# A change to a kernel

A Trainium2 kernel in Tile. Each change is traced through the code before it is run; then its result is given, and at the end why.

## The inputs

From the reference program:

~~~python
kernel_name = 'mk_adj_resnorm_d2_adj_512_871908'
def setup_inputs(seed: int = 0):
    np.random.seed(seed)
    _w = jnp.asarray
    def _rec_inputs():
        import jax
        import jax.numpy as jnp
        _gk = jax.random.key(seed)
        x = -0.001547 + 1.001 * jax.random.normal(jax.random.fold_in(_gk, 1), (128, 128, 512), jnp.float32)
        _a = jax.random.bernoulli(jax.random.fold_in(_gk, 2), 0.0625, (128, 128))
        _a = jnp.logical_or(_a, jnp.swapaxes(_a, -1, -2))
        _a = jnp.logical_or(_a, jnp.eye(128, dtype=bool))
        _af = _a.astype(jnp.float32)
        _af = _af * jax.random.uniform(jax.random.fold_in(_gk, 3), (128, 128), jnp.float32, 0.05, 0.237401)
        adj = _af
        return x, adj
    x, adj = _rec_inputs()
    def _L0_gnn_setup():
        import jax, jax.numpy as jnp
        import numpy as np
        key = jax.random.key(seed)
        k1, k2, k3, k4 = jax.random.split(key, 4)
        B, D, N = (4, 128, 512)
        scale = 1.0 / np.sqrt(2 * D)
        x = jax.random.normal(k1, (B, D, N), dtype=jnp.float32)
        W1 = jax.random.normal(k2, (D, D), dtype=jnp.float32) * scale
        W2 = jax.random.normal(k3, (D, D), dtype=jnp.float32) * scale
        b = jax.random.normal(k4, (D,), dtype=jnp.float32) * scale
        return {'x': x, 'W1': W1, 'W2': W2, 'b': b}
    _L0_gnn_all = _L0_gnn_setup()
    _L0_gnn_in = {k: v for k, v in _L0_gnn_all.items() if k in ('b', )}
    del _L0_gnn_all
    def _L1_gnn_setup():
        import jax, jax.numpy as jnp
        import numpy as np
        B, N, D, H = (16, 1025, 512, 8)
        LN_EPS = 1e-05
        def _make_mask(key, n):
            n_proto = n - 1
            adj = jax.random.bernoulli(key, 0.03, (n_proto, n_proto)).astype(jnp.float32)
            adj = jnp.clip(adj + adj.T + jnp.eye(n_proto, dtype=jnp.float32), 0.0, 1.0)
            mask = jnp.zeros((n, n), dtype=jnp.float32)
            mask = mask.at[0, :].set(1.0).at[:, 0].set(1.0)
            mask = mask.at[1:, 1:].set(adj)
            return mask
        key = jax.random.key(seed)
        ks = jax.random.split(key, 7)
        s = 1.0 / np.sqrt(D)
        return {'x': jax.random.normal(ks[0], (B, N, D), dtype=jnp.float32), 'w_qkv': jax.random.uniform(ks[1], (D, 3 * D), dtype=jnp.float32, minval=-s, maxval=s), 'w_proj': jax.random.uniform(ks[2], (D, D), dtype=jnp.float32, minval=-s, maxval=s), 'b_proj': jnp.zeros((D,), dtype=jnp.float32), 'ln_gamma': jnp.ones((D,), dtype=jnp.float32), 'ln_beta': jnp.zeros((D,), dtype=jnp.float32), 'attn_mask': _make_mask(ks[3], N)}
    _L1_gnn_all = _L1_gnn_setup()
    _L1_gnn_in = {k: v for k, v in _L1_gnn_all.items() if k in ('w_qkv', 'w_proj', 'b_proj', 'ln_gamma', 'ln_beta', )}
    del _L1_gnn_all
    return {
        "x": x,
        "adj": adj,
        "L0_gnn_b": _L0_gnn_in["b"],
        "L1_gnn_w_qkv": _L1_gnn_in["w_qkv"],
        "L1_gnn_w_proj": _L1_gnn_in["w_proj"],
        "L1_gnn_b_proj": _L1_gnn_in["b_proj"],
        "L1_gnn_ln_gamma": _L1_gnn_in["ln_gamma"],
        "L1_gnn_ln_beta": _L1_gnn_in["ln_beta"],
    }
~~~

## The kernel

This version passes the check below.

~~~python
from contextlib import ExitStack
import concourse.bass as bass
import concourse.tile as tile
from concourse import mybir
from concourse.masks import make_identity
from concourse._compat import with_exitstack
FP = mybir.dt.float32
FR = mybir.dt.float32r
I32 = mybir.dt.int32
AF = mybir.ActivationFunctionType
ALU = mybir.AluOpType
AX = mybir.AxisListType
H = 8
EPS = 1e-5
MASKED = -1e30
HIGH = -4096
HALF = 4096.0
@with_exitstack
def tile_adj_resnorm_d2(
    ctx: ExitStack,
    tc: tile.TileContext,
    x: bass.AP,
    adj: bass.AP,
    b0: bass.AP,
    w_qkv: bass.AP,
    w_proj: bass.AP,
    b_proj: bass.AP,
    ln_gamma: bass.AP,
    ln_beta: bass.AP,
    out: bass.AP,
):
    nc = tc.nc
    B, T, D = x.shape
    P = 128
    assert T == P and D == 512 and B % 4 == 0
    G = 4
    NG = B // G
    KC = D // P
    HD = D // H
    HP = H // 2
    scale = HD ** -0.5
    const = ctx.enter_context(tc.tile_pool(name="const", bufs=1))
    xpool = ctx.enter_context(tc.tile_pool(name="xpool", bufs=7))
    group = ctx.enter_context(tc.tile_pool(name="group", bufs=1))
    work = ctx.enter_context(tc.tile_pool(name="work", bufs=2))
    small = ctx.enter_context(tc.tile_pool(name="small", bufs=4))
    dram = ctx.enter_context(tc.tile_pool(name="dram", bufs=16, space=bass.MemoryType.DRAM))
    ps_1 = ctx.enter_context(tc.tile_pool(name="ps_1", bufs=4, space=bass.MemoryType.PSUM))
    ps_2 = ctx.enter_context(tc.tile_pool(name="ps_2", bufs=2, space=bass.MemoryType.PSUM))
    xs, x1s, rms, pa, mv0s, pts, hs, forms = {}, {}, {}, {}, {}, {}, {}, {}
    pps, qkTs, vs, pscs, es, ppts, eTs = {}, {}, {}, {}, {}, {}, {}
    pavs, oTs, xbs, pos, os, mv1s, norms = {}, {}, {}, {}, {}, {}, {}
    def load_x(b):
        xt = xpool.tile([P, D], FP, tag="xt", name=f"xt_{b}")
        nc.sync.dma_start(xt, x[b])
        xs[b] = xt
    adj_sb = const.tile([P, P], FP, name="adj_sb")
    nc.scalar.dma_start(adj_sb, adj)
    b0_sb = const.tile([P, 1], FP, name="b0_sb")
    nc.scalar.dma_start(b0_sb, b0.rearrange("(p o) -> p o", o=1))
    ident = const.tile([P, P], FP, name="ident")
    make_identity(nc, ident)
    adjT_ps = ps_1.tile([P, P], FP, tag="ps1", name="adjT_ps")
    nc.tensor.transpose(adjT_ps, adj_sb, ident)
    adjT = const.tile([P, P], FP, name="adjT")
    nc.vector.tensor_copy(adjT, adjT_ps)
    mask = const.tile([P, P], FP, name="mask")
    nc.vector.tensor_scalar(mask, adj_sb, 0.0, MASKED, op0=ALU.is_equal, op1=ALU.mult)
    mask_b = mask[:, None, :].to_broadcast([P, H, P])
    w_h = const.tile([P, KC, 3 * D], FR, name="w_h")
    w_l = const.tile([P, KC, 3 * D], FR, name="w_l")
    w_d = const.tile([P, KC, 3 * D], FR, name="w_d")
    raws = {}
    def part(c):
        if c < KC:
            return w_qkv[c * P : (c + 1) * P, 2 * D :], lambda w: w[:, c, 2 * D :]
        n, k = divmod(c - KC, 2)
        cs = slice(k * D + n * P, k * D + (n + 1) * P)
        return w_qkv[:, cs].rearrange("(c p) f -> p c f", p=P), lambda w: w[:, :, cs]
    def load_w(c):
        raws[c] = work.tile([P, D], FP, tag="o", bufs=5, name=f"wraw_{c}")
        src, _ = part(c)
        nc.sync.dma_start(raws[c] if c < KC else raws[c].rearrange("p (c f) -> p c f", c=KC), src)
    def split_w(c):
        dst = part(c)[1]
        shape = (lambda t: t) if c < KC else lambda t: t.rearrange("p (c f) -> p c f", c=KC)
        raw = raws.pop(c)
        wh = work.tile([P, D], FP, tag="xh", name=f"wh_{c}")
        nc.vector.tensor_scalar(wh.bitcast(I32), raw.bitcast(I32), HIGH, None, op0=ALU.bitwise_and)
        nc.scalar.copy(dst(w_h), shape(wh))
        nc.vector.tensor_tensor(raw, raw, wh, op=ALU.subtract)
        nc.scalar.activation(dst(w_l), shape(raw), AF.Copy, scale=HALF)
        nc.vector.scalar_tensor_tensor(
            dst(w_d), shape(wh), -1.0 / HALF, shape(raw), op0=ALU.mult, op1=ALU.add,
        )
    wproj_sb = const.tile([P, KC, D], FP, name="wproj_sb")
    def row(vec):
        return bass.AP(tensor=vec.tensor, offset=vec.offset, ap=[[0, P], [1, D]])
    bproj_sb = const.tile([P, D], FP, name="bproj_sb")
    gamma_sb = const.tile([P, D], FP, name="gamma_sb")
    mhalf = const.tile([P, G], FP, name="mhalf")
    nc.vector.memset(mhalf, -0.5)
    nc.scalar.activation(mhalf, mhalf, AF.Copy)
    def load_rest():
        nc.sync.dma_start(wproj_sb, w_proj.rearrange("(c p) f -> p c f", p=P))
        nc.sync.dma_start(bproj_sb, row(b_proj))
        nc.sync.dma_start(gamma_sb, row(ln_gamma))
    def norm_of(mv, n, name):
        ve = small.tile([P, n], FP, tag=f"ve{n}", name=f"ve_{name}")
        nc.gpsimd.tensor_scalar(ve, mv[:, :, 1], EPS, None, op0=ALU.add)
        r = small.tile([P, n], FP, tag=f"rstd{n}", name=f"rstd_{name}")
        nc.gpsimd.tensor_tensor(r, ve, mhalf[:, :n], op=ALU.pow)
        return r
    def shift_of(mv, r, n, name):
        nm = small.tile([P, n], FP, tag=f"nm{n}", name=f"nm_{name}")
        nc.gpsimd.tensor_scalar(nm, mv[:, :, 0], -1.0, None, op0=ALU.mult)
        nc.gpsimd.tensor_tensor(nm, nm, r, op=ALU.mult)
        return nm
    def stats(mv, src, name):
        st = small.tile([P, 6], FP, tag="bnst", name=f"st_{name}")
        nc.vector.bn_stats(st, src)
        nc.vector.bn_aggr(mv, st)
    def conv(b):
        g, i = divmod(b, G)
        if i == 0:
            rms[g] = small.tile([P, G], FP, tag="rm", name=f"rm_{g}")
        pa[b] = ps_1.tile([P, D], FP, tag="ps1", name=f"pa_{b}")
        nc.tensor.matmul(pa[b], adjT, xs[b], start=True, stop=True)
    def conv_max(b):
        g, i = divmod(b, G)
        nc.vector.tensor_reduce(rms[g][:, i : i + 1], pa.pop(b), AX.X, ALU.max)
    def relu_0(b, n):
        g, i = divmod(b, G)
        r = rms[g][:, i : i + n]
        nc.gpsimd.tensor_scalar(r, r, b0_sb, 0.0, op0=ALU.add, op1=ALU.max)
        if i == 0:
            mv0s[g] = small.tile([P, G, 2], FP, tag="mv0", name=f"mv0_{g}")
    def add_0(b):
        g, i = divmod(b, G)
        nc.scalar.activation(xs[b], xs[b], AF.Identity, bias=rms[g][:, i : i + 1])
    def stats_0(b):
        g, i = divmod(b, G)
        stats(mv0s[g][:, i, :], xs[b], f"0_{b}")
    def rstd_0(b, n):
        g, i = divmod(b, G)
        mv = mv0s[g][:, i : i + n, :]
        rstd = norm_of(mv, n, f"0_{b}")
        nm = shift_of(mv, rstd, n, f"0_{b}")
        for k in range(n):
            norms[b + k, 0] = rstd[:, k : k + 1], nm[:, k : k + 1]
    def norm_0(b):
        rstd, nm = norms.pop((b, 0))
        nc.scalar.activation(xs[b], xs[b], AF.Identity, bias=nm, scale=rstd)
    def keep_0(b):
        x1s[b] = dram.tile([P, D], FP, tag="x1", name=f"x1_{b}")
        nc.sync.dma_start(x1s[b], xs[b])
    def transpose_x(b):
        g, i = divmod(b, G)
        pts[b] = ps_1.tile([P, KC, P], FP, tag="ps1", name=f"ptx_{b}")
        xt = xs[b]
        for c in range(KC):
            nc.tensor.transpose(pts[b][:, c, :], xt[:, c * P : (c + 1) * P], ident)
    def split_x(b):
        g, i = divmod(b, G)
        if i == 0:
            forms[g] = [
                group.tile([P, KC, G, P], FR, tag=f"x{n}", name=f"x{n}_{g}") for n in "hld"
            ]
        fh, fl, fd = (f[:, :, i, :] for f in forms[g])
        pt = pts.pop(b)
        xh = work.tile([P, KC, P], FP, tag="xh", name=f"xh_{b}")
        nc.vector.tensor_scalar(xh.bitcast(I32), pt.bitcast(I32), HIGH, None, op0=ALU.bitwise_and)
        hs[b] = fh, xh
        nc.vector.tensor_tensor(fl, pt, xh, op=ALU.subtract)
        nc.vector.scalar_tensor_tensor(
            fd, fl.bitcast(FP), -HALF, xh, op0=ALU.mult, op1=ALU.add,
        )
    def split_high(b):
        nc.scalar.copy(*hs.pop(b))
    def product(key, two, terms):
        if two:
            pp = ps_2.tile([P, 2, D], FP, tag="ps2", name=f"pp_{key}")
            pm, pd = pp[:, 0, :], pp[:, 1, :]
        else:
            pm = ps_1.tile([P, D], FP, tag="ps1", name=f"pm_{key}")
            pd = ps_1.tile([P, D], FP, tag="ps1", name=f"pd_{key}")
        for kc in range(KC):
            h, l, _ = terms(kc)
            nc.tensor.matmul(pm, *h, start=(kc == 0), stop=False)
            nc.tensor.matmul(pm, *l, start=False, stop=(kc == KC - 1))
        for kc in range(KC):
            nc.tensor.matmul(pd, *terms(kc)[2], start=(kc == 0), stop=(kc == KC - 1))
        pps[key] = pm, pd
    def dense(g, j):
        parts = [*zip(forms[g], (w_h, w_l, w_d))]
        if j < G:
            product((g, j), j % 2 == 0, lambda kc: [(f[:, kc, j, :], w[:, kc, 2 * D :]) for f, w in parts])
            return
        c, k = divmod(j - G, 2)
        cs = slice(k * D + c * P, k * D + (c + 1) * P)
        product(
            (g, j), j % 2 == 0,
            lambda kc: [(w[:, kc, cs], f[:, kc].rearrange("p g t -> p (g t)")) for f, w in parts],
        )
    def dense_to(g, j):
        if g not in vs:
            vs[g] = group.tile([P, G, D], FP, tag="v", bufs=2, name=f"v_{g}")
            qkTs[g] = group.tile([P, 2 * KC, G, P], FP, tag="qkT", name=f"qkT_{g}")
        if j < G:
            return vs[g][:, j, :]
        c, k = divmod(j - G, 2)
        return qkTs[g][:, k * KC + c].rearrange("p g t -> p (g t)")
    def dense_main(g, j):
        nc.scalar.activation(dense_to(g, j), pps[g, j][0], AF.Copy, scale=1.0 + 1.0 / HALF)
    def dense_rest(g, j):
        dst = dense_to(g, j)
        nc.vector.tensor_tensor(dst, dst, pps.pop((g, j))[1], op=ALU.add)
    def scores(b):
        g, i = divmod(b, G)
        qkT = qkTs[g]
        pscs[b] = psc = ps_2.tile([P, 2, HP, P], FP, tag="ps2", name=f"psc_{b}")
        for hp in range(HP):
            for s in range(2):
                hs = slice(s * HD, (s + 1) * HD)
                nc.tensor.matmul(
                    psc[:, s, hp, :], qkT[hs, hp, i, :], qkT[hs, KC + hp, i, :],
                    start=True, stop=True,
                )
    def masked(b):
        e = work.tile([P, H, P], FP, tag="e", bufs=4, name=f"e_{b}")
        nc.vector.scalar_tensor_tensor(
            e, pscs.pop(b).rearrange("p s a m -> p (s a) m"), scale, mask_b,
            op0=ALU.mult, op1=ALU.add,
        )
        es[b] = e
    def row_max(b):
        nmax = small.tile([P, H], FP, tag="nmax", name=f"nmax_{b}")
        nc.vector.tensor_reduce(nmax, es[b], AX.X, ALU.max, negate=True)
        es[b] = es[b], nmax
    def exps(b):
        e, nmax = es[b]
        sums = small.tile([P, H], FP, tag="sums", name=f"sums_{b}")
        for j in range(H):
            nc.scalar.activation(
                e[:, j, :], e[:, j, :], AF.Exp, bias=nmax[:, j : j + 1],
                accum_out=sums[:, j : j + 1],
            )
        es[b] = e, sums
    def weights(b):
        e, sums = es[b]
        nc.vector.reciprocal(sums, sums)
        nc.vector.tensor_tensor(e, e, sums[:, :, None].to_broadcast([P, H, P]), op=ALU.mult)
    def transpose_e(b):
        e, _ = es.pop(b)
        ppts[b] = ps_2.tile([P, H, P], FP, tag="ps2", name=f"ppt_{b}")
        for j in range(H):
            nc.tensor.transpose(ppts[b][:, j, :], e[:, j, :], ident)
    def weights_T(b):
        eTs[b] = work.tile([P, H, P], FP, tag="eT", bufs=1, name=f"eT_{b}")
        nc.scalar.copy(eTs[b], ppts.pop(b))
    def attend(b):
        g, i = divmod(b, G)
        eT = eTs.pop(b)
        pavs[b] = ps_1.tile([P, HP, P], FP, tag="ps1", name=f"pav_{b}")
        for hp in range(HP):
            for s in range(2):
                h = 2 * hp + s
                nc.tensor.matmul(
                    pavs[b][s * HD : (s + 1) * HD, hp, :], vs[g][:, i, h * HD : (h + 1) * HD],
                    eT[:, s * HP + hp, :], start=True, stop=True,
                )
    def heads(b):
        oTs[b] = work.tile([P, HP, P], FP, tag="oT", name=f"oT_{b}")
        nc.scalar.copy(oTs[b], pavs.pop(b))
    def residual(b):
        xbs[b] = work.tile([P, D], FP, tag="xb", bufs=4, name=f"xb_{b}")
        nc.sync.dma_start(xbs[b], x1s.pop(b))
    def residual_beta(b):
        nc.gpsimd.dma_start(xbs[b], row(ln_beta), accum_op=ALU.add)
    def project(b):
        oT = oTs.pop(b)
        pos[b] = ps_1.tile([P, D], FP, tag="ps1", name=f"po_{b}")
        for c in range(KC):
            nc.tensor.matmul(
                pos[b], oT[:, c, :], wproj_sb[:, c, :], start=(c == 0), stop=(c == KC - 1),
            )
    def projected(b):
        os[b] = work.tile([P, D], FP, tag="o", bufs=5, name=f"o_{b}")
        nc.vector.tensor_tensor(os[b], pos.pop(b), bproj_sb, op=ALU.add)
        if b < B - G:
            nc.gpsimd.dma_start(xbs[b], os[b], accum_op=ALU.add)
    def stats_1(b):
        mv1s[b] = small.tile([P, 1, 2], FP, tag="mv1", name=f"mv1_{b}")
        stats(mv1s[b][:, 0, :], os[b], f"1_{b}")
        norms[b, 1] = norm_of(mv1s[b], 1, f"1_{b}")
    def norm_1(b):
        o = os[b]
        if b >= B - G:
            nc.vector.tensor_tensor(xbs[b], xbs[b], o, op=ALU.add)
        nc.vector.scalar_tensor_tensor(
            o, o, mv1s.pop(b)[:, 0, 0:1], gamma_sb, op0=ALU.subtract, op1=ALU.mult,
        )
        nc.vector.scalar_tensor_tensor(
            o, o, norms.pop((b, 1)), xbs.pop(b), op0=ALU.mult, op1=ALU.add,
        )
    def stats_2(b):
        mv = small.tile([P, 1, 2], FP, tag="mv2", name=f"mv2_{b}")
        stats(mv[:, 0, :], os[b], f"2_{b}")
        rstd = norm_of(mv, 1, f"2_{b}")
        norms[b, 2] = rstd, shift_of(mv, rstd, 1, f"2_{b}")
    def norm_2(b):
        o = os.pop(b)
        rstd, nm = norms.pop((b, 2))
        nc.scalar.activation(o, o, AF.Identity, bias=nm, scale=rstd)
        nc.sync.dma_start(out[b], o)
    plan = []
    def at(place, f, *a):
        plan.append((place, len(plan), f, a))
    CHUNK, DENSE, STEP = 2.8, 33.9, 7.85
    PERIOD = DENSE + G * STEP
    def normed(b, u, v, w, z):
        at(u, stats_1, b)
        at(v, norm_1, b)
        at(w, stats_2, b)
        at(z, norm_2, b)
    def attention(g, t, step):
        for i in range(G):
            u = t + step * i
            now, last, nxt, far = (
                (lambda place, f, *a, k=k: at(u + place, f, (g + k) * G + i, *a))
                if 0 <= g + k < NG else (lambda *a: None)
                for k in (0, -1, 1, 2)
            )
            back = 4.45 - step if i else 0.0
            last(back, transpose_e)
            last(back + 1.1, weights_T)
            now(1.4 if i else 2.3, scores)
            now(2.6 if i else 3.4, masked)
            now(3.5, row_max)
            now(6.3, exps)
            if g >= 0:
                nxt(2.5 if i else 1.0, transpose_x)
                nxt(3.0 if i else 1.5, split_x)
                nxt(4.6, split_high)
            if g >= 0:
                far(-20.0, load_x)
                far((1.3, 2.9, 2.9, 4.9)[i], conv)
                far((2.2, 3.8, 3.8, 5.8)[i], conv_max)
            last(3.5, attend)
            last(4.4, heads)
            last(5.4, project)
            last(8.8, projected)
            last(-12.0, residual)
            last(-8.0, residual_beta)
            if NG - 1 <= g:
                v = u + 8.9 if g == NG else u + 12.5 + 2.0 * i
                normed((g - 1) * G + i, v, v + 1.5, v + 3.1, v + (8.6 if g == NG else 5.6))
                now(10.0, weights)
    def dense_steps(g, js, t):
        for n, j in enumerate(js):
            u = t + CHUNK * n
            at(u, dense, g, j)
            at(u + 1.9, dense_main, g, j)
            at(u + CHUNK, dense_rest, g, j)
    def beside_dense(g, t):
        if g + 1 < NG:
            b = (g + 1) * G
            u = t if g else t + 19.5
            at(u - 1.0, relu_0, b, G)
            for i in range(G):
                at(u + 0.6 + 1.3 * i, add_0, b + i)
                at(u + 1.3 + 1.3 * i, stats_0, b + i)
            at(u + 6.5, rstd_0, b, G)
            for i in range(G):
                at(u + 9.0 + 1.0 * i, norm_0, b + i)
                at(u + 10.0 + 1.0 * i, keep_0, b + i)
        for i in range(G):
            if g > 0:
                at(t + 6.0 + 3.0 * i, weights, (g - 1) * G + i)
            if g > 1:
                u = t + (10.0 + 5.0 * i if g < NG - 1 else (4.0, 9.0, 14.0, 27.6)[i])
                normed((g - 2) * G + i, u, u + 2.0, u + 3.5, u + 6.0)
    for b in range(G):
        at(-20, load_x, b)
        u = -15 + 1.75 * b
        at(u, conv, b)
        at(u + 1.8, conv_max, b)
        at(u + 2.5, relu_0, b, 1)
        at(u + 2.9, add_0, b)
        at(u + 3.6, stats_0, b)
        at(u + 4.5, rstd_0, b, 1)
        at(u + 6.0, norm_0, b)
        at(u + 7.0, keep_0, b)
        at(u + 7.0, transpose_x, b)
        at(u + 8.2 + 0.7 * b, split_x, b)
        at(u + 8.9 + 0.7 * b, split_high, b)
        if b < 3:
            at(-16, load_x, G + b)
        else:
            at(2, load_x, G + b)
        at(11.1, conv, G + b)
        at(12 + b, conv_max, G + b)
    places = [-10.5, -8.9, -7.2, -4.9] + [5 + 3.0 * n for n in range(2 * KC)]
    for c, place in enumerate(places):
        at(places[c - 5] + 0.1 if c >= 5 else -19, load_w, c)
        at(place, split_w, c)
    at(places[-1], load_rest)
    for g in range(NG):
        t = PERIOD * g
        beside_dense(g, t)
        if g < NG - 1:
            dense_steps(g, range(3 * KC), t)
            attention(g, t + DENSE, STEP)
        else:
            dense_steps(g, range(G, 3 * KC), t)
            t += 2 * KC * CHUNK + 0.4
            attention(g, t, 6.6)
            t += G * 6.6
            dense_steps(g, range(G), t)
            attention(NG, t + G * CHUNK + 0.4, 5.6)
    def run(steps, engines):
        with tc.manual_schedule(engines=engines):
            for _, _, f, a in steps:
                f(*a)
    plan.sort(key=lambda p: p[:2])
    run([p for p in plan if p[0] < 0], None)
    run([p for p in plan if p[0] >= 0], {mybir.EngineType.PE, mybir.EngineType.Activation})
_INS = [
    "x", "adj", "L0_gnn_b", "L1_gnn_w_qkv", "L1_gnn_w_proj", "L1_gnn_b_proj",
    "L1_gnn_ln_gamma", "L1_gnn_ln_beta",
]
def kernel(**inputs):
    import numpy as _np
    import concourse.bacc as _bacc
    import concourse.tile as _tile
    from concourse.bass_utils import run_bass_kernel_spmd as _run
    nc = _bacc.Bacc("TRN2", target_bir_lowering=False, num_devices=1)
    arrays, args = {}, []
    for name in _INS:
        a = _np.ascontiguousarray(inputs[name])
        arrays[f"in_{name}_dram"] = a
        args.append(nc.dram_tensor(f"in_{name}_dram", a.shape, mybir.dt.from_np(a.dtype), kind="ExternalInput").ap())
    args.append(nc.dram_tensor("out_dram", inputs["x"].shape, FP, kind="ExternalOutput").ap())
    with _tile.TileContext(nc) as tc:
        tile_adj_resnorm_d2(tc, *args)
    r = _run(nc, [arrays], core_ids=[0])
    return r.results[0]["out_dram"]
~~~

## The check

Each version is built for the chip and then run in the instruction-level simulator with its race detector on. The run must end, and the outputs must be finite and agree with the reference within bounds. A version can fail by a data race, a semaphore race, a deadlock, NaN or inf, wrong values, a read of memory that it has not written, or a refusal by the build. The simulator fills memory that was never written with NaN and refuses most reads of bytes that still belong to an earlier tile. Tile gives a tile its slot at its first write; tiles of one tag take their slots in the order in which the code first writes them, while other ready work may be reordered; a deadlock over slots is found when the kernel is built.

## Change 1, to the kernel above

~~~diff
--- before.py
+++ after.py
@@ -40,21 +40,21 @@
     HP = H // 2
     scale = HD ** -0.5
     const = ctx.enter_context(tc.tile_pool(name="const", bufs=1))
-    xpool = ctx.enter_context(tc.tile_pool(name="xpool", bufs=7))
+    xpool = ctx.enter_context(tc.tile_pool(name="xpool", bufs=6))
     group = ctx.enter_context(tc.tile_pool(name="group", bufs=1))
     work = ctx.enter_context(tc.tile_pool(name="work", bufs=2))
     small = ctx.enter_context(tc.tile_pool(name="small", bufs=4))
     dram = ctx.enter_context(tc.tile_pool(name="dram", bufs=16, space=bass.MemoryType.DRAM))
     ps_1 = ctx.enter_context(tc.tile_pool(name="ps_1", bufs=4, space=bass.MemoryType.PSUM))
     ps_2 = ctx.enter_context(tc.tile_pool(name="ps_2", bufs=2, space=bass.MemoryType.PSUM))
-    xs, x1s, rms, pa, mv0s, pts, hs, forms = {}, {}, {}, {}, {}, {}, {}, {}
+    xs, x1s, rms, pa, mv0s, pts, hs = {}, {}, {}, {}, {}, {}, {}
     pps, qkTs, vs, pscs, es, ppts, eTs = {}, {}, {}, {}, {}, {}, {}
-    pavs, oTs, xbs, pos, os, mv1s, norms = {}, {}, {}, {}, {}, {}, {}
+    pavs, oTs, xbs, os, mv1s, norms = {}, {}, {}, {}, {}, {}
     def load_x(b):
         xt = xpool.tile([P, D], FP, tag="xt", name=f"xt_{b}")
         nc.sync.dma_start(xt, x[b])
         xs[b] = xt
-    adj_sb = const.tile([P, P], FP, name="adj_sb")
+    adj_sb = work.tile([P, D], FP, tag="xh", name="adj_sb")[:, :P]
     nc.scalar.dma_start(adj_sb, adj)
     b0_sb = const.tile([P, 1], FP, name="b0_sb")
     nc.scalar.dma_start(b0_sb, b0.rearrange("(p o) -> p o", o=1))
@@ -70,40 +70,47 @@
     w_h = const.tile([P, KC, 3 * D], FR, name="w_h")
     w_l = const.tile([P, KC, 3 * D], FR, name="w_l")
     w_d = const.tile([P, KC, 3 * D], FR, name="w_d")
+    p_h = const.tile([P, KC, D], FR, name="p_h")
+    p_l = const.tile([P, KC, D], FR, name="p_l")
+    p_d = const.tile([P, KC, D], FR, name="p_d")
+    qkv_forms, proj_forms = (w_h, w_l, w_d), (p_h, p_l, p_d)
     raws = {}
     def part(c):
         if c < KC:
-            return w_qkv[c * P : (c + 1) * P, 2 * D :], lambda w: w[:, c, 2 * D :]
+            return w_qkv[c * P : (c + 1) * P, 2 * D :], [w[:, c, 2 * D :] for w in qkv_forms]
+        if c >= 3 * KC:
+            c -= 3 * KC
+            return w_proj[c * P : (c + 1) * P, :], [w[:, c, :] for w in proj_forms]
         n, k = divmod(c - KC, 2)
         cs = slice(k * D + n * P, k * D + (n + 1) * P)
-        return w_qkv[:, cs].rearrange("(c p) f -> p c f", p=P), lambda w: w[:, :, cs]
+        return w_qkv[:, cs].rearrange("(c p) f -> p c f", p=P), [w[:, :, cs] for w in qkv_forms]
+    def shaped(c, t):
+        return t.rearrange("p (c f) -> p c f", c=KC) if KC <= c < 3 * KC else t
     def load_w(c):
-        raws[c] = work.tile([P, D], FP, tag="o", bufs=5, name=f"wraw_{c}")
-        src, _ = part(c)
-        nc.sync.dma_start(raws[c] if c < KC else raws[c].rearrange("p (c f) -> p c f", c=KC), src)
+        if c < 3 * KC:
+            raws[c] = work.tile([P, H * P], FP, tag="e", bufs=4, name=f"wraw_{c}")[:, :D]
+        else:
+            raws[c] = work.tile([P, D], FP, tag="o", bufs=4, name=f"wraw_{c}")
+        nc.sync.dma_start(shaped(c, raws[c]), part(c)[0])
     def split_w(c):
-        dst = part(c)[1]
-        shape = (lambda t: t) if c < KC else lambda t: t.rearrange("p (c f) -> p c f", c=KC)
+        _, (dst_h, dst_l, dst_d) = part(c)
         raw = raws.pop(c)
         wh = work.tile([P, D], FP, tag="xh", name=f"wh_{c}")
         nc.vector.tensor_scalar(wh.bitcast(I32), raw.bitcast(I32), HIGH, None, op0=ALU.bitwise_and)
-        nc.scalar.copy(dst(w_h), shape(wh))
+        nc.scalar.copy(dst_h, shaped(c, wh))
         nc.vector.tensor_tensor(raw, raw, wh, op=ALU.subtract)
-        nc.scalar.activation(dst(w_l), shape(raw), AF.Copy, scale=HALF)
+        nc.scalar.activation(dst_l, shaped(c, raw), AF.Copy, scale=HALF)
         nc.vector.scalar_tensor_tensor(
-            dst(w_d), shape(wh), -1.0 / HALF, shape(raw), op0=ALU.mult, op1=ALU.add,
-        )
-    wproj_sb = const.tile([P, KC, D], FP, name="wproj_sb")
+            dst_d, shaped(c, wh), -1.0 / HALF, shaped(c, raw), op0=ALU.mult, op1=ALU.add,
+        )
     def row(vec):
         return bass.AP(tensor=vec.tensor, offset=vec.offset, ap=[[0, P], [1, D]])
-    bproj_sb = const.tile([P, D], FP, name="bproj_sb")
     gamma_sb = const.tile([P, D], FP, name="gamma_sb")
     mhalf = const.tile([P, G], FP, name="mhalf")
     nc.vector.memset(mhalf, -0.5)
+    square = const.tile([P, D], mybir.dt.bfloat16, name="square")
     nc.scalar.activation(mhalf, mhalf, AF.Copy)
-    def load_rest():
-        nc.sync.dma_start(wproj_sb, w_proj.rearrange("(c p) f -> p c f", p=P))
-        nc.sync.dma_start(bproj_sb, row(b_proj))
+    def load_gamma():
         nc.sync.dma_start(gamma_sb, row(ln_gamma))
     def norm_of(mv, n, name):
         ve = small.tile([P, n], FP, tag=f"ve{n}", name=f"ve_{name}")
@@ -123,7 +130,7 @@
     def conv(b):
         g, i = divmod(b, G)
         if i == 0:
-            rms[g] = small.tile([P, G], FP, tag="rm", name=f"rm_{g}")
+            rms[g] = small.tile([P, G], FP, tag="rm", bufs=2, name=f"rm_{g}")
         pa[b] = ps_1.tile([P, D], FP, tag="ps1", name=f"pa_{b}")
         nc.tensor.matmul(pa[b], adjT, xs[b], start=True, stop=True)
     def conv_max(b):
@@ -133,21 +140,31 @@
         g, i = divmod(b, G)
         r = rms[g][:, i : i + n]
         nc.gpsimd.tensor_scalar(r, r, b0_sb, 0.0, op0=ALU.add, op1=ALU.max)
+    def add_0(b):
+        g, i = divmod(b, G)
         if i == 0:
-            mv0s[g] = small.tile([P, G, 2], FP, tag="mv0", name=f"mv0_{g}")
-    def add_0(b):
-        g, i = divmod(b, G)
-        nc.scalar.activation(xs[b], xs[b], AF.Identity, bias=rms[g][:, i : i + 1])
+            mv0s[g] = [small.tile([P, G], FP, tag=f"{n}0", bufs=2, name=f"{n}0_{g}") for n in ("sum", "ssq")]
+        nc.scalar.activation(
+            xs[b], xs[b], AF.Identity, bias=rms[g][:, i : i + 1], accum_out=mv0s[g][0][:, i : i + 1],
+        )
+    def mean_0(b, n):
+        g, i = divmod(b, G)
+        m = mv0s[g][0][:, i : i + n]
+        nc.gpsimd.tensor_scalar(m, m, -1.0 / D, None, op0=ALU.mult)
     def stats_0(b):
         g, i = divmod(b, G)
-        stats(mv0s[g][:, i, :], xs[b], f"0_{b}")
+        nc.scalar.activation(
+            square, xs[b], AF.Square, bias=mv0s[g][0][:, i : i + 1],
+            accum_out=mv0s[g][1][:, i : i + 1],
+        )
     def rstd_0(b, n):
         g, i = divmod(b, G)
-        mv = mv0s[g][:, i : i + n, :]
-        rstd = norm_of(mv, n, f"0_{b}")
-        nm = shift_of(mv, rstd, n, f"0_{b}")
+        nmean, ssq = (m[:, i : i + n] for m in mv0s[g])
+        nc.gpsimd.tensor_scalar(ssq, ssq, 1.0 / D, EPS, op0=ALU.mult, op1=ALU.add)
+        nc.gpsimd.tensor_tensor(ssq, ssq, mhalf[:, :n], op=ALU.pow)
+        nc.gpsimd.tensor_tensor(nmean, nmean, ssq, op=ALU.mult)
         for k in range(n):
-            norms[b + k, 0] = rstd[:, k : k + 1], nm[:, k : k + 1]
+            norms[b + k, 0] = ssq[:, k : k + 1], nmean[:, k : k + 1]
     def norm_0(b):
         rstd, nm = norms.pop((b, 0))
         nc.scalar.activation(xs[b], xs[b], AF.Identity, bias=nm, scale=rstd)
@@ -160,23 +177,20 @@
         xt = xs[b]
         for c in range(KC):
             nc.tensor.transpose(pts[b][:, c, :], xt[:, c * P : (c + 1) * P], ident)
-    def split_x(b):
-        g, i = divmod(b, G)
-        if i == 0:
-            forms[g] = [
-                group.tile([P, KC, G, P], FR, tag=f"x{n}", name=f"x{n}_{g}") for n in "hld"
-            ]
-        fh, fl, fd = (f[:, :, i, :] for f in forms[g])
-        pt = pts.pop(b)
-        xh = work.tile([P, KC, P], FP, tag="xh", name=f"xh_{b}")
-        nc.vector.tensor_scalar(xh.bitcast(I32), pt.bitcast(I32), HIGH, None, op0=ALU.bitwise_and)
-        hs[b] = fh, xh
-        nc.vector.tensor_tensor(fl, pt, xh, op=ALU.subtract)
+    x_forms = [group.tile([P, KC, G, P], FR, name=f"x_{n}") for n in "hld"]
+    def split(key, src, dsts):
+        fh, fl, fd = dsts
+        xh = work.tile([P, KC, P], FP, tag="xh", name=f"xh_{key}")
+        nc.vector.tensor_scalar(xh.bitcast(I32), src.bitcast(I32), HIGH, None, op0=ALU.bitwise_and)
+        hs[key] = fh, xh
+        nc.vector.tensor_tensor(fl, src, xh, op=ALU.subtract)
         nc.vector.scalar_tensor_tensor(
             fd, fl.bitcast(FP), -HALF, xh, op0=ALU.mult, op1=ALU.add,
         )
-    def split_high(b):
-        nc.scalar.copy(*hs.pop(b))
+    def split_x(b):
+        split(b, pts.pop(b), [f[:, :, b % G, :] for f in x_forms])
+    def split_high(key):
+        nc.scalar.copy(*hs.pop(key))
     def product(key, two, terms):
         if two:
             pp = ps_2.tile([P, 2, D], FP, tag="ps2", name=f"pp_{key}")
@@ -192,9 +206,9 @@
             nc.tensor.matmul(pd, *terms(kc)[2], start=(kc == 0), stop=(kc == KC - 1))
         pps[key] = pm, pd
     def dense(g, j):
-        parts = [*zip(forms[g], (w_h, w_l, w_d))]
+        parts = [*zip(x_forms, qkv_forms)]
         if j < G:
-            product((g, j), j % 2 == 0, lambda kc: [(f[:, kc, j, :], w[:, kc, 2 * D :]) for f, w in parts])
+            product((g, j), False, lambda kc: [(f[:, kc, j, :], w[:, kc, 2 * D :]) for f, w in parts])
             return
         c, k = divmod(j - G, 2)
         cs = slice(k * D + c * P, k * D + (c + 1) * P)
@@ -203,11 +217,12 @@
             lambda kc: [(w[:, kc, cs], f[:, kc].rearrange("p g t -> p (g t)")) for f, w in parts],
         )
     def dense_to(g, j):
-        if g not in vs:
-            vs[g] = group.tile([P, G, D], FP, tag="v", bufs=2, name=f"v_{g}")
+        if j < G:
+            if (g, j) not in vs:
+                vs[g, j] = group.tile([P, D], FP, tag="v", bufs=5, name=f"v_{g}_{j}")
+            return vs[g, j]
+        if g not in qkTs:
             qkTs[g] = group.tile([P, 2 * KC, G, P], FP, tag="qkT", name=f"qkT_{g}")
-        if j < G:
-            return vs[g][:, j, :]
         c, k = divmod(j - G, 2)
         return qkTs[g][:, k * KC + c].rearrange("p g t -> p (g t)")
     def dense_main(g, j):
@@ -260,33 +275,43 @@
         nc.scalar.copy(eTs[b], ppts.pop(b))
     def attend(b):
         g, i = divmod(b, G)
-        eT = eTs.pop(b)
+        eT, v = eTs.pop(b), vs.pop((g, i))
         pavs[b] = ps_1.tile([P, HP, P], FP, tag="ps1", name=f"pav_{b}")
         for hp in range(HP):
             for s in range(2):
                 h = 2 * hp + s
                 nc.tensor.matmul(
-                    pavs[b][s * HD : (s + 1) * HD, hp, :], vs[g][:, i, h * HD : (h + 1) * HD],
+                    pavs[b][s * HD : (s + 1) * HD, hp, :], v[:, h * HD : (h + 1) * HD],
                     eT[:, s * HP + hp, :], start=True, stop=True,
                 )
     def heads(b):
-        oTs[b] = work.tile([P, HP, P], FP, tag="oT", name=f"oT_{b}")
-        nc.scalar.copy(oTs[b], pavs.pop(b))
+        oTs[b] = [work.tile([P, HP, P], FR, tag=f"o{n}", bufs=1, name=f"o{n}_{b}") for n in "hld"]
+        split(("o", b), pavs.pop(b), oTs[b])
     def residual(b):
-        xbs[b] = work.tile([P, D], FP, tag="xb", bufs=4, name=f"xb_{b}")
+        xbs[b] = work.tile([P, D], FP, tag="xb", bufs=3, name=f"xb_{b}")
         nc.sync.dma_start(xbs[b], x1s.pop(b))
     def residual_beta(b):
         nc.gpsimd.dma_start(xbs[b], row(ln_beta), accum_op=ALU.add)
     def project(b):
-        oT = oTs.pop(b)
-        pos[b] = ps_1.tile([P, D], FP, tag="ps1", name=f"po_{b}")
-        for c in range(KC):
-            nc.tensor.matmul(
-                pos[b], oT[:, c, :], wproj_sb[:, c, :], start=(c == 0), stop=(c == KC - 1),
+        parts = [*zip(oTs.pop(b), proj_forms)]
+        product(("o", b), b % G != 0, lambda kc: [(f[:, kc, :], w[:, kc, :]) for f, w in parts])
+    def projected_main(b):
+        os[b] = work.tile([P, D], FP, tag="o", bufs=4, name=f"o_{b}")
+        if b < B - G:
+            nc.scalar.activation(os[b], pps["o", b][0], AF.Copy, scale=1.0 + 1.0 / HALF)
+        else:
+            nc.vector.scalar_tensor_tensor(
+                os[b], pps["o", b][0], 1.0 + 1.0 / HALF, xs["bias"], op0=ALU.mult, op1=ALU.add,
             )
-    def projected(b):
-        os[b] = work.tile([P, D], FP, tag="o", bufs=5, name=f"o_{b}")
-        nc.vector.tensor_tensor(os[b], pos.pop(b), bproj_sb, op=ALU.add)
+    def projected_rest(b):
+        nc.vector.tensor_tensor(os[b], os[b], pps.pop(("o", b))[1], op=ALU.add)
+    def bias(b):
+        if b < B - G:
+            nc.gpsimd.dma_start(os[b], row(b_proj), accum_op=ALU.add)
+    def load_bias():
+        xs["bias"] = xpool.tile([P, D], FP, tag="xt", name="bias")
+        nc.sync.dma_start(xs["bias"], row(b_proj))
+    def residual_o(b):
         if b < B - G:
             nc.gpsimd.dma_start(xbs[b], os[b], accum_op=ALU.add)
     def stats_1(b):
@@ -316,61 +341,75 @@
     plan = []
     def at(place, f, *a):
         plan.append((place, len(plan), f, a))
-    CHUNK, DENSE, STEP = 2.8, 33.9, 7.85
-    PERIOD = DENSE + G * STEP
+    CHUNK = 2.8
+    STARTS = [0.0, 7.3, 17.4, 27.5, 34.8]
+    DENSE = (2 * KC + 2) * CHUNK
+    PERIOD = DENSE + STARTS[-1]
     def normed(b, u, v, w, z):
+        at(u - 14.0, residual, b)
+        at(u - 10.0, residual_beta, b)
+        at(u - 4.0, residual_o, b)
         at(u, stats_1, b)
         at(v, norm_1, b)
         at(w, stats_2, b)
         at(z, norm_2, b)
-    def attention(g, t, step):
+    def projection(b, u):
+        at(u, project, b)
+        at(u + 1.9, projected_main, b)
+        at(u + 2.8, projected_rest, b)
+        at(u + 3.0, bias, b)
+    def attention(g, t, starts):
         for i in range(G):
-            u = t + step * i
+            u = t + starts[i]
             now, last, nxt, far = (
                 (lambda place, f, *a, k=k: at(u + place, f, (g + k) * G + i, *a))
                 if 0 <= g + k < NG else (lambda *a: None)
                 for k in (0, -1, 1, 2)
             )
-            back = 4.45 - step if i else 0.0
-            last(back, transpose_e)
-            last(back + 1.1, weights_T)
-            now(1.4 if i else 2.3, scores)
-            now(2.6 if i else 3.4, masked)
+            last(0.0, transpose_e)
+            last(1.0, weights_T)
+            now(0.95, scores)
+            now(2.1, masked)
             now(3.5, row_max)
             now(6.3, exps)
-            if g >= 0:
-                nxt(2.5 if i else 1.0, transpose_x)
-                nxt(3.0 if i else 1.5, split_x)
-                nxt(4.6, split_high)
-            if g >= 0:
-                far(-20.0, load_x)
-                far((1.3, 2.9, 2.9, 4.9)[i], conv)
-                far((2.2, 3.8, 3.8, 5.8)[i], conv_max)
-            last(3.5, attend)
-            last(4.4, heads)
-            last(5.4, project)
-            last(8.8, projected)
-            last(-12.0, residual)
-            last(-8.0, residual_beta)
+            nxt(2.0, transpose_x)
+            nxt(2.5, split_x)
+            nxt(3.3, split_high)
+            u += 2.5
+            if i and 0 < g:
+                projection((g - 1) * G + i - 1, u)
+                u += 2.8
+            last(0.0, attend)
+            last(1.0, heads)
+            last(1.7, lambda b: split_high(("o", b)))
+            u += 1.0
+            if 0 < g != NG - 1 and i < G - 1:
+                dense_step(min(g, NG - 1), i + 1, u)
+                u += 2.8
+            far(-20.0, load_x)
+            far(0.0, conv)
+            far(1.0, conv_max)
             if NG - 1 <= g:
                 v = u + 8.9 if g == NG else u + 12.5 + 2.0 * i
                 normed((g - 1) * G + i, v, v + 1.5, v + 3.1, v + (8.6 if g == NG else 5.6))
                 now(10.0, weights)
+    def dense_step(g, j, u):
+        at(u, dense, g, j)
+        at(u + 1.9, dense_main, g, j)
+        at(u + CHUNK, dense_rest, g, j)
     def dense_steps(g, js, t):
         for n, j in enumerate(js):
-            u = t + CHUNK * n
-            at(u, dense, g, j)
-            at(u + 1.9, dense_main, g, j)
-            at(u + CHUNK, dense_rest, g, j)
+            dense_step(g, j, t + CHUNK * n)
     def beside_dense(g, t):
         if g + 1 < NG:
             b = (g + 1) * G
             u = t if g else t + 19.5
-            at(u - 1.0, relu_0, b, G)
+            at(u + 0.5, relu_0, b, G)
             for i in range(G):
-                at(u + 0.6 + 1.3 * i, add_0, b + i)
-                at(u + 1.3 + 1.3 * i, stats_0, b + i)
-            at(u + 6.5, rstd_0, b, G)
+                at(u + 0.6 + 0.9 * i, add_0, b + i)
+                at(u + 5.0 + 0.9 * i, stats_0, b + i)
+            at(u + 4.5, mean_0, b, G)
+            at(u + 8.0, rstd_0, b, G)
             for i in range(G):
                 at(u + 9.0 + 1.0 * i, norm_0, b + i)
                 at(u + 10.0 + 1.0 * i, keep_0, b + i)
@@ -387,6 +426,7 @@
         at(u + 1.8, conv_max, b)
         at(u + 2.5, relu_0, b, 1)
         at(u + 2.9, add_0, b)
+        at(u + 3.3, mean_0, b, 1)
         at(u + 3.6, stats_0, b)
         at(u + 4.5, rstd_0, b, 1)
         at(u + 6.0, norm_0, b)
@@ -394,30 +434,48 @@
         at(u + 7.0, transpose_x, b)
         at(u + 8.2 + 0.7 * b, split_x, b)
         at(u + 8.9 + 0.7 * b, split_high, b)
-        if b < 3:
+        if b < 2:
             at(-16, load_x, G + b)
         else:
             at(2, load_x, G + b)
         at(11.1, conv, G + b)
         at(12 + b, conv_max, G + b)
-    places = [-10.5, -8.9, -7.2, -4.9] + [5 + 3.0 * n for n in range(2 * KC)]
+    places = [-10.5, -8.9, -7.2, -4.9] + [5 + 3.0 * n for n in range(2 * KC)] + [56, 62, 68, 74]
     for c, place in enumerate(places):
         at(places[c - 5] + 0.1 if c >= 5 else -19, load_w, c)
         at(place, split_w, c)
-    at(places[-1], load_rest)
+    at(places[3 * KC - 1], load_gamma)
+    at(PERIOD * (NG - 1), load_bias)
+    t = 0.0
     for g in range(NG):
-        t = PERIOD * g
         beside_dense(g, t)
+        if g == 0:
+            dense_steps(g, range(3 * KC), t)
+            t += 3 * KC * CHUNK
+            attention(g, t, (0.0, 4.5, 9.0, 13.5))
+            t += 18.0
+            continue
+        chunks = [*range(G, 3 * KC)]
+        dense_steps(g, chunks[:1], t)
+        t += CHUNK
+        if g > 1:
+            projection((g - 1) * G - 1, t)
+            t += CHUNK
+        dense_steps(g, chunks[1:], t)
+        t += len(chunks[1:]) * CHUNK
         if g < NG - 1:
-            dense_steps(g, range(3 * KC), t)
-            attention(g, t + DENSE, STEP)
+            dense_step(g, 0, t)
+            t += CHUNK
+            attention(g, t, STARTS)
+            t += STARTS[-1]
         else:
-            dense_steps(g, range(G, 3 * KC), t)
-            t += 2 * KC * CHUNK + 0.4
-            attention(g, t, 6.6)
-            t += G * 6.6
-            dense_steps(g, range(G), t)
-            attention(NG, t + G * CHUNK + 0.4, 5.6)
+            attention(g, t, (0.0, 3.6, 10.0, 16.4))
+            t += 22.8
+            dense_step(g, 0, t)
+            projection(g * G - 1, t + CHUNK)
+            t += 2 * CHUNK
+            attention(NG, t, (0.0, 6.0, 15.0, 24.0))
+            projection(B - 1, t + 32.0)
     def run(steps, engines):
         with tc.manual_schedule(engines=engines):
             for _, _, f, a in steps:
~~~

### Trace

1. Hunks in order.
- `xpool` bufs 7→6 (tag `xt`); `adj_sb` moves to tag `xh`.
- New const `p_h/p_l/p_d` [P,4,512] FR; `load_w` uses tag `e` (c<12) or tag `o` (4 slots, c=12..15); `wproj_sb`, `bproj_sb` removed; bf16 `square` added.
- Layer-0 statistics via ScalarE `accum_out` into tags `sum0`, `ssq0`; `rm` bufs 2.
- `x_forms` are single tiles; `split` shared with `heads`.
- `v` per row, 5 slots; `oh/ol/od` one slot each; `xb` 3 slots; projection as a three-form `product`; bias by accumulating DMA or `xs["bias"]` (tag `xt`).
- New schedule: `STARTS`, `projection`, `residual*` moved into `normed`, `load_bias` at `PERIOD*(NG-1)`.

2. SBUF bytes per partition. Const: ident, adjT, mask 1536; `w_*` 73728; `p_*` 24576; gamma 2048; square 1024; about 64 more: 102976. xt 12288; forms 24576; v 10240; qkT 16384; xh 4096; e 16384; eT 4096; oh/ol/od 6144; xb 6144; o 8192: 108544. Sum 211520. Old version: const 2048+73728+8192+4096+64 = 88128; xt 14336, forms 24576, v 16384, qkT 16384, o 10240, xh 4096, e 16384, eT 4096, oT 4096, xb 8192 = 118784; sum 206912. The Trainium skill, "SBUF — State Buffer", gives about 208 KiB usable, leaving about 1,300 for `small`. At 32 bytes per slot: bnst, ve1, rstd1, nm1, nmax, sums, mv1, mv2 at 4 slots = 1024; rm, sum0, ssq0 at 2 slots = 192; 1216. Total 212736, about 100 under. It fits narrowly.

3. Timeline. DENSE=28, PERIOD=62.8. g=0: attention at 33.6, ends 51.6. g=1: 9 chunks, attention at 76.8, ends 111.6. For g≥2, T_g = 111.6+62.8(g−2), attention at A=T+28 up to g=30. T_31=1932.8; `load_bias` at 62.8·31=1946.8.

4. Does `xt` with 6 slots close a cycle? Tile b is freed after `transpose_x` and `keep_0`. In attention(g), g≥1, the `far` offset is 3.5 for i=0, 2.5+2.8+1+2.8=9.1 for i=1,2, 6.3 for i=3, and i=0 adds 2.8: 6.3. Loads of group g+2 stand at A−13.7, A−3.6, A+6.5, A+13.8; convs at A+6.3, 16.4, 26.5, 33.8. Group g+1 holds four slots, freed by transposes at A+2, 9.3, 19.4, 29.5. Loads 0,1 take the two spare slots; load 2 needs A+2, load 3 needs A+9.3, both earlier than the load. For g=0 (A=33.6): loads of 8..11 at 17.1, 21.6, 26.1, 30.6 while 4..7 are live; 10 and 11 need transposes at 35.6, 40.1, before their convs at 46.1, 50.6. The sync queue is not in the manual engine set, so `keep_0` of 4..7 (29.5–32.5) is not pinned behind them. Start: 0..5 fill six slots, 6,7 load at place 2 after transposes 0,1. The bias tile at 1946.8 comes after all x tiles are released. Closed.

5. Tags `e` and `o` for weights. wraw 0..4 load at −19 in 4 `e` slots; wraw_4 waits for `split_w(0)` at −10.5 and is needed at 5. wraw 12..15 load at places[7..10]+0.1 into four `o` slots, split at 56, 62, 68, 74. First `projected_main(0)` sits at 76.8+7.3+2.5+1.9=88.5, so slots and `p_*` are ready.

6. Tag `xh`, 2 slots. `adj_sb` is released after the mask. In attention: `split_x` at 2.5, `split_high` 3.3; `heads` at 3.5 (i=0) or 6.3, its high copy 0.7 later. At most two live, each consumed on ScalarE in plan order.

7. Are `x_forms` overwritten before the v product reads them? `split_x` of group g+1 row i at starts[i]+2.5; `dense(g,i+1)` reads row i+1 at starts[i]+3.5 or +6.3, before starts[i+1]+2.5. Row 0 is read at A−2.8. For g=31 no `nxt` exists; rows 1..3 are read in attention(NG) with `min(g, NG-1)`. Each row is read before replacement.

8. Tag `v`, 5 slots. Group g−1 holds four, v(g,0) the fifth. v(g,1) is written at +3.5+1.9, after `attend` of (g−1,0) at +2.5; likewise later rows. In g=31, attends free group 30; v(31,0) at the end, v(31,i+1) before `attend` i+1: A'+3.5+2.8=6.3 against 6+5.3=11.3. No cycle.

9. Single-slot `oh/ol/od`: `project` of row i−1 at +2.5 precedes `heads` of row i at +6.3; row 3 is projected at T+2.8 of the next period, before the next `heads`. `pavs` layout [P,HP,P] matches `w_proj` chunk c. The split algebra is the one of `dense`.

10. Tag `o`, 4 slots, and `xb`, 3 slots, steady state. Group g−2 rows 0..2 are written in attention(g−1), row 3 at T+4.7; norms end at T+16..31. Next write o(g−1,0) at T+28+7.3+4.4=39.7. Four live. `xb` b is written at u−14 = T−4, 1, 6, 11, freed at u+2 = 12, 17, 22, 27. The fourth at T+11 waits for `norm_1` at T+12 on VectorE; its first consumer is at T+21, so the wait resolves. `residual_o` at u−4 = T+6.. follows `bias` (row 3: T+5.8 against T+21).

11. Last periods, T=T_31. Group 29: u=4, 9, 14, 27.6; `residual_o` row 0 at T, fine. A=T+25.2+... : 2.8+2.8+19.6=25.2. Group 30: u offsets 3.5, 3.6+6.3=9.9, 16.3, 22.7; v=A+16, 24.4, 32.8, 41.2. `projection` row 0 at A+6.1, bias A+9.1, `residual_o` at A+12; row 1 at 12.5/15.5 against 20.4; row 2 18.9/21.9 against 28.8; row 3 at A+25.6/28.6 against 37.2. Order holds. A'=A+28.4. Group 31: offsets i=0: 6.3; i=1: 6+9.1=15.1; i=2: 24.1; i=3: 30.3; v=A'+15.2, 24, 33, 39.2. Projections at A'+8.5, 17.5, 26.5, 32, `projected_rest` 2.8 later, all before v. Slots of `o`: o(31,0) at A+38.8 needs o(30,0) freed at A+21.6; o(31,1) at A+47.8 needs A+30. `weights` for group 31 at A+13.5..32.7; `transpose_e` at A'=28.4, 34.4, 43.4, 52.4, each after its `weights`. In attention(31), `masked` i at +2.1 follows `transpose_e` i at 0, so four `e` slots suffice.

12. DRAM `x1`: group g+1 kept at T_g+10, read at T_{g+3}−4..+11. Group g+4 keeps at T_{g+3}+10: four groups, 16 tiles; group g+5 comes a period later. Each is kept before it is read.

13. PSUM. `ps1` (4): i=0: ptx 2–2.5, pav 2.5–3.5, pm/pd 3.5–6.3, pa 6.3. At A, v(g,0) pair ends. `project` i=0 uses ps1 at T+... only for b%4==0, at starts[1]+2.5..5.3, beside ptx and then pav at 5.3: four at most. `ps2` (2): ppt 0–1, psc 0.95–2.1, pp 2.5–5.3. In the dense phase j=4 (ps2) and projection row 3 (ps2), then j=5 on ps1. No over-subscription.

14. Statistics. `sum0` is written per column by `add_0`, scaled by −1/D in `mean_0` (4.5, after adds ≤3.3, before squares ≥5.0); `rstd_0` at 8.0 follows the last square at 7.7; `norm_0` from 9. `accum_out` usage equals that in `exps`, each column written once. `relu_0` at T+0.5 follows `conv_max` at A+34.8=T. For g=0, 20.0 after 15. `bias` DMA precedes `stats_1`.

15. Weighing. No cycle, stale read or wrong formula was found. The riskiest point is SBUF space, about 100 bytes under the limit, then the `xt` waits at g=0, closed by `nxt(2.0, transpose_x)`. The forecast is a pass.

Verdict before the run: it passes the check (chance of passing: 66 in 100).

### Result

The version passed the check. It also gave the right result on a Trainium2 chip.

## Why change 1 passed

A near version read memory that it had not written, or went out of bounds:

~~~text
RuntimeError: Attempt to read data for sbuf tensor rm_2_592 (id: 81) accessed memory that's potentially conflicting with
  - rm_0_131 (line 133, id: 34)
~~~

From that version to this one:

~~~diff
--- before.py
+++ after.py
@@ -405,5 +405,5 @@
             b = (g + 1) * G
             u = t if g else t + 19.5
-            at(u - 1.0, relu_0, b, G)
+            at(u + 0.5, relu_0, b, G)
             for i in range(G):
                 at(u + 0.6 + 0.9 * i, add_0, b + i)
~~~

The place that decides it is `relu_0`. For a whole group it reads all four columns of `rms[g]`, and `conv_max` writes one column per call. The plan is traced in sorted order of place, so a read placed before its write finds bytes the tile has not written. The ordering rule comes from the code (`plan.sort`); the refusal comes from the message.

The change moved `conv_max` later, to `far(1.0, conv_max)`. For group 2, `attention(0)` starts at 33.6, and row 3 has u = 33.6+13.5+2.5+1.0 = 50.6, so column 3 of `rm_2` is written at 51.6. `beside_dense(1, 51.6)` places `at(u + 0.5, relu_0, b, G)` at 52.1, after that write and before the first `add_0` at 52.2. Later groups keep the same 0.5 margin: the write is at A+34.8, which is the next t.

The near version kept `at(u - 1.0, relu_0, b, G)`, which gives 50.6, ahead of the write. With `bufs=2` on tag `rm`, `rm_2` reuses the slot of `rm_0`, which is the pair in the message. The message names neither the instruction nor the column, but the diff moves only `relu_0`, and column 3 is the only column still unwritten at 50.6 (column 2 is written at 47.1).

In the kernel before the change, `u - 1.0` was safe: the last `conv_max` stood at 33.9+23.55+5.8 = 63.25 into the period and `relu_0` at 64.3.

The trace in hindsight. Step 14 held the deciding check: `relu_0` at T+0.5 follows `conv_max` at A+34.8 = T. It skipped group 2 (51.6 against 52.1), the case the near version failed on, and step 15 did not rank this margin.

Step 10 is false in "its first consumer is at T+21": `residual_beta` accumulates into that `xb` tile at 25−10 = T+15, still after the slot frees at T+12.

Step 2 rested on a 32-byte slot size given without a source and an approximate 208 KiB limit; the pass settles that the space fits, not the exact margin. Step 14 accepted the new `accum_out` by likeness to `exps`; the simulator and chip results settle that, and the `xt` waits.

To carry over. When a change re-times a plan of steps sorted by place, recompute for each tile filled column by column that the last column's write sorts before the first whole-tile read. Do it for the specially scheduled first groups as well as the steady period.
